# Earlier first routing pass, bias split and slot-row loads in the fused attention and MoE kernel

A Trainium2 kernel in raw Bass, reviewed for correctness before it was run.

## The reference

~~~python
import numpy as np
import jax
import jax.numpy as jnp
def _softmax(x, axis=-1):
    return jax.nn.softmax(x, axis=axis)
def _gelu(x):
    return jax.nn.gelu(x, approximate=True)
def _silu(x):
    return jax.nn.silu(x)
def _sigmoid(x):
    return jax.nn.sigmoid(x)
def _layernorm(x, axis=-1, eps=1e-05):
    m = jnp.mean(x, axis=axis, keepdims=True)
    v = jnp.var(x, axis=axis, keepdims=True)
    return (x - m) / jnp.sqrt(v + eps)
def _scatter_add(tgt, idx, src, axis=0):
    return tgt.at[idx].add(src)
def _segment_sum(src, seg, n):
    return jax.ops.segment_sum(src, seg, n)
kernel_name = 'mk_seq_postln_d1_jaxref_r8_83b021'
def setup_inputs(seed: int=0):
    np.random.seed(seed)
    _w = jnp.asarray
    def _L0_attn_setup():
        import jax, jax.numpy as jnp
        import numpy as np
        B, S, D = (4, 256, 128)
        def _xavier(key, shape):
            bound = float(np.sqrt(6.0 / (shape[0] + shape[1])))
            return jax.random.uniform(key, shape, dtype=jnp.float32, minval=-bound, maxval=bound)
        key = jax.random.key(seed)
        k0, k1, k2, k3 = jax.random.split(key, 4)
        return {'embeddings': jax.random.normal(k0, (B, S, D), dtype=jnp.float32), 'W_Q': _xavier(k1, (D, D)), 'W_K': _xavier(k2, (D, D)), 'W_V': _xavier(k3, (D, D))}
    _L0_attn_in = _L0_attn_setup()
    def _L0_ffn_setup():
        import jax, jax.numpy as jnp
        import numpy as np
        TOP_K = 2
        TEMP = 0.9
        EPS = 1e-05
        B, S, D, F, E = (2, 256, 128, 512, 8)
        def _moe_forward(x, gate_w, gate_b, w1, b1, w2, b2, ln_g, ln_b):
            logits = (x @ gate_w + gate_b) / TEMP
            topk_vals, topk_idx = jax.lax.top_k(logits, TOP_K)
            keep = jax.nn.one_hot(topk_idx, E, dtype=jnp.bool_).any(-2)
            masked = jnp.where(keep, logits, -jnp.inf)
            gate_probs = jax.nn.softmax(masked, axis=-1)
            h = jnp.einsum('bsd,edf->bsef', x, w1) + b1
            h = jax.nn.gelu(h, approximate=False)
            expert_out = jnp.einsum('bsef,efd->bsed', h, w2) + b2
            out = jnp.einsum('bse,bsed->bsd', gate_probs, expert_out)
            mu = out.mean(-1, keepdims=True)
            var = out.var(-1, keepdims=True)
            out = (out - mu) / jnp.sqrt(var + EPS) * ln_g + ln_b
            return out
        key = jax.random.key(seed)
        ks = jax.random.split(key, 4)
        scale_in = 1.0 / np.sqrt(D)
        scale_ff = 1.0 / np.sqrt(F)
        return {'x': jax.random.normal(ks[0], (B, S, D), jnp.float32), 'gate_w': jax.random.normal(ks[1], (D, E), jnp.float32) * scale_in, 'gate_b': jnp.zeros((E,), jnp.float32), 'w1': jax.random.normal(ks[2], (E, D, F), jnp.float32) * scale_in, 'b1': jnp.zeros((E, F), jnp.float32), 'w2': jax.random.normal(ks[3], (E, F, D), jnp.float32) * scale_ff, 'b2': jnp.zeros((E, D), jnp.float32), 'ln_g': jnp.ones((D,), jnp.float32), 'ln_b': jnp.zeros((D,), jnp.float32)}
    _L0_ffn_in = _L0_ffn_setup()
    _d = {'L0_attn_embeddings': _L0_attn_in['embeddings'], 'L0_attn_W_Q': _L0_attn_in['W_Q'], 'L0_attn_W_K': _L0_attn_in['W_K'], 'L0_attn_W_V': _L0_attn_in['W_V'], 'L0_ffn_gate_w': _L0_ffn_in['gate_w'], 'L0_ffn_gate_b': _L0_ffn_in['gate_b'], 'L0_ffn_w1': _L0_ffn_in['w1'], 'L0_ffn_b1': _L0_ffn_in['b1'], 'L0_ffn_w2': _L0_ffn_in['w2'], 'L0_ffn_b2': _L0_ffn_in['b2'], 'L0_ffn_ln_g': _L0_ffn_in['ln_g'], 'L0_ffn_ln_b': _L0_ffn_in['ln_b']}
    _x0 = _d['L0_attn_embeddings']
    _d['L0_attn_embeddings'] = jax.random.normal(jax.random.fold_in(jax.random.key(seed), 1), (8, 512, 128), dtype=_x0.dtype)
    del _x0
    return _d
def reference(L0_attn_embeddings, L0_attn_W_Q, L0_attn_W_K, L0_attn_W_V, L0_ffn_gate_w, L0_ffn_gate_b, L0_ffn_w1, L0_ffn_b1, L0_ffn_w2, L0_ffn_b2, L0_ffn_ln_g, L0_ffn_ln_b):
    def _L0_attn_ref(embeddings, W_Q, W_K, W_V):
        import jax, jax.numpy as jnp
        import numpy as np
        B, S, D = (4, 256, 128)
        def _xavier(key, shape):
            bound = float(np.sqrt(6.0 / (shape[0] + shape[1])))
            return jax.random.uniform(key, shape, dtype=jnp.float32, minval=-bound, maxval=bound)
        _, seq_len, d = embeddings.shape
        Q = embeddings @ W_Q
        K = embeddings @ W_K
        V = embeddings @ W_V
        scale = 1.0 / jnp.sqrt(jnp.float32(d))
        scores = jnp.einsum('bqd,bkd->bqk', Q, K) * scale
        causal = jnp.tril(jnp.ones((seq_len, seq_len), dtype=bool))
        scores = jnp.where(causal[None, :, :], scores, -jnp.inf)
        probs = jax.nn.softmax(scores, axis=-1)
        return jnp.einsum('bqk,bkd->bqd', probs, V)
    def _L0_ffn_ref(x, gate_w, gate_b, w1, b1, w2, b2, ln_g, ln_b):
        import jax, jax.numpy as jnp
        import numpy as np
        TOP_K = 2
        TEMP = 0.9
        EPS = 1e-05
        B, S, D, F, E = (2, 256, 128, 512, 8)
        def _moe_forward(x, gate_w, gate_b, w1, b1, w2, b2, ln_g, ln_b):
            logits = (x @ gate_w + gate_b) / TEMP
            topk_vals, topk_idx = jax.lax.top_k(logits, TOP_K)
            keep = jax.nn.one_hot(topk_idx, E, dtype=jnp.bool_).any(-2)
            masked = jnp.where(keep, logits, -jnp.inf)
            gate_probs = jax.nn.softmax(masked, axis=-1)
            h = jnp.einsum('bsd,edf->bsef', x, w1) + b1
            h = jax.nn.gelu(h, approximate=False)
            expert_out = jnp.einsum('bsef,efd->bsed', h, w2) + b2
            out = jnp.einsum('bse,bsed->bsd', gate_probs, expert_out)
            mu = out.mean(-1, keepdims=True)
            var = out.var(-1, keepdims=True)
            out = (out - mu) / jnp.sqrt(var + EPS) * ln_g + ln_b
            return out
        return _moe_forward(x, gate_w, gate_b, w1, b1, w2, b2, ln_g, ln_b)
    x = L0_attn_embeddings
    x = _layernorm(x + _L0_attn_ref(x, L0_attn_W_Q, L0_attn_W_K, L0_attn_W_V), axis=-1)
    x = _layernorm(x + _L0_ffn_ref(x, L0_ffn_gate_w, L0_ffn_gate_b, L0_ffn_w1, L0_ffn_b1, L0_ffn_w2, L0_ffn_b2, L0_ffn_ln_g, L0_ffn_ln_b), axis=-1)
    return x
_drawn_inputs = setup_inputs
def setup_inputs(seed=0):
    import zlib
    import numpy as np
    out = dict(_drawn_inputs(seed))
    spreads = {'L0_ffn_gate_b': (0.0, 0.1),
     'L0_ffn_b1': (0.0, 0.1),
     'L0_ffn_b2': (0.0, 0.1),
     'L0_ffn_ln_g': (1.0, 0.2),
     'L0_ffn_ln_b': (0.0, 0.1)}
    factors = {}
    for name, (base, spread) in spreads.items():
        noise = np.random.default_rng([zlib.crc32(name.encode()), seed]).standard_normal(out[name].shape)
        drawn = base * np.exp(spread * noise) if base else spread * noise
        out[name] = jnp.asarray(drawn.astype(out[name].dtype))
    for name, factor in factors.items():
        out[name] = (out[name] * factor).astype(out[name].dtype)
    return out
~~~

## The kernel before

This version passed the check below.

Parts that the change does not touch are left out, as marked.

~~~python
from contextlib import ExitStack
import concourse.bass as bass
from concourse import mybir
F32 = mybir.dt.float32
F16 = mybir.dt.float16
BF16 = mybir.dt.bfloat16
I32 = mybir.dt.int32
U32 = mybir.dt.uint32
U8 = mybir.dt.uint8
ALU = mybir.AluOpType
ACT = mybir.ActivationFunctionType
AX = mybir.AxisListType
P = 128
GROUPS = (5, 3)
UNROLL = 8
LAG = 3
W1_LAG = 3
AHEAD = 2
PAUSE = 200
TEMPERATURE = 0.9
EPS = 1e-5
BSCALE = 64.0
MASKED = -1e30
RSQRT_MAGIC = float(0x5F3759DF)
def moe_block(nc, emb, W_Q, W_K, W_V, gate_w, gate_b, w1, b1, w2, b2, ln_g, ln_b, out):
    B, S, D = emb.shape
    E, _, F = w1.shape
    TB = S // P
    NT = B * TB
    N = NT * P
    FC = F // P
    TOPK = 2
    SCALE = float(D) ** -0.5
    G = len(GROUPS)
# ... lines 35 to 40 left out
    SLOTS = sum(region[g] * E + (E - 1) * P for g in range(G))
    J = sum(group_tiles)
    MOST_TILES = max(group_tiles)
    BODIES = -(-J // UNROLL)
    LAST = J - (BODIES - 1) * UNROLL
    BOUND = group_first[1] // UNROLL
    BLOCKS = 2 * E - 1
    ROW = D + 2
    GATE, BACK = D, D + 1
    slots = nc.dram_tensor("slots", [SLOTS, ROW], F32, kind="Internal").ap()
    returned = nc.dram_tensor("returned", [TOPK * N + G * BLOCKS * P, D], F32, kind="Internal").ap()
    ctx = ExitStack()
    with ctx:
        def sb(name, shape, dt=F32):
            return ctx.enter_context(nc.sbuf_tensor(name, shape, dt))
        def sem(name):
            return ctx.enter_context(nc.semaphore(name))
# ... lines 58 to 76 left out
        OFF = [P * i * (i + 1) // 2 for i in range(TB + 1)]
# ... lines 78 to 121 left out
        LO = 32
# ... lines 123 to 127 left out
        RING = 4
# ... lines 129 to 134 left out
        Y_RING = 16
        y = x[:, 0:Y_RING, :]
        SETS = []
# ... lines 138 to 145 left out
        bank = [ctx.enter_context(nc.psum_tensor(f"bank{i}", [P, 512], F32)) for i in range(8)]
# ... lines 147 to 194 left out
        NCONST, FIRST_CONST = 14 + len(SETS), 4
        UNITS = 3
        UNIT = [(0, 1), (2,), (3,)]
# ... lines 198 to 203 left out
        LOAD_AT = group_first[1] + 14
        ADD_AT = group_first[1] + 7
        FINAL_AT = group_first[1] + 8
        UNITS_A_TILE = 2
        EARLY_TILES, LATE_TILES = (SETS[n][1] - SETS[n][0] for n in (0, 2))
        LATE_ACT = LATE_TILES // 4 * 2
        NORM_AT = ((0, 0, FINAL_AT + 7), (1, 0, FINAL_AT + 12), (0, 1, FINAL_AT + 18))
        @block.sync
        def _(sp):
# ... lines 213 to 215 left out
            def copy_rows(b):
                tiles = slice(b * TB, (b + 1) * TB)
                sp.wait_ge(xn_ready, b + 1)
                sp.dma_start(rows[:, 1, tiles, 0:D], rows[:, 0, tiles, 0:D]).then_inc(rows_copied[b], 16)
            def fill_pads(g, e, at):
                sp.dma_start(slots[bass.ds(at, P), :], empty[:, g * BLOCKS + e, :]).then_inc(padded_out[g], 16)
            def pad_rows(g):
                _, at = nc.values_load_multi_w_load_instructions(
                    pad_at[0:1, g, :], engines=[mybir.EngineType.SP], min_val=0, max_val=SLOTS - P,
                    skip_runtime_bounds_check_because="a region has room for a tile behind its last row")
                return at
            def tile_rows(first, n):
                _, at = nc.values_load_multi_w_load_instructions(
                    row_of[0:1, bass.ds(first, n)], engines=[mybir.EngineType.SP], min_val=0, max_val=SLOTS - P,
                    skip_runtime_bounds_check_because="table_link() computes a tile's first row")
                return at
            def tile_experts(first, n):
                _, e = nc.values_load_multi_w_load_instructions(
# ... lines 234 to 236 left out
            def load_w1(j, e):
                sp.wait_ge(h_psum, j - UNROLL + 1)
                sp.dma_start(w1_now[:, j % UNROLL, :], w1[bass.ds(e, 1)].rearrange("a p f -> (a p) f")).then_inc(w1_loaded[j % UNROLL], 16)
            def load_slots(s, at):
                sp.dma_start(slot_x[:, s, :], slots[bass.ds(at, P), :]).then_inc(slot_loaded[s], 16)
            def load_pair(n):
                t0, t1, _ = SETS[n]
# ... lines 244 to 261 left out
            for e in range(E):
                sp.dma_start(w1_all[:, e, :], w1[e]).then_inc(ew_loaded, 16)
                sp.dma_start(w2_all[:, e * FC * D:(e + 1) * FC * D].rearrange("p (c d) -> p c d", c=FC),
                             w2[e].rearrange("(c p) d -> p c d", p=P)).then_inc(ew_loaded, 16)
            sp.wait_ge(const_ready, NCONST)
            for g in range(G):
                first = region_0[g] + region[g] * E
                sp.dma_start(slots[first:first + (E - 1) * P, :].rearrange("(j p) w -> p j w", p=P),
                             empty[:, g * BLOCKS + E:(g + 1) * BLOCKS, :]).then_inc(emptied, 16)
            for b in range(group_b0[1]):
                copy_rows(b)
            copy_rows(group_b0[1])
            sp.wait_ge(numbers_ready, 1)
            for e, at in enumerate(pad_rows(0)):
                fill_pads(0, e, at)
            rest = list(range(group_b0[1] + 1, B))
            for b in rest[:-1]:
                copy_rows(b)
            sp.wait_ge(dispatched[0], 16 * TOPK * GROUPS[0] * TB)
            sp.wait_ge(padded_out[0], 16 * E)
            sp.wait_ge(emptied, 16 * G)
            for s, at in enumerate(tile_rows(0, UNROLL)):
                load_slots(s, at)
            copy_rows(rest[-1])
            def body(i, pads=()):
                tiles = LAST if isinstance(i, int) and i == BODIES - 1 else UNROLL
                at = tile_rows(i * UNROLL, tiles)
                late = isinstance(i, int) and i >= BOUND
                first_w1 = max(i * UNROLL - W1_LAG, BOUND * UNROLL) if late else 0
                experts = tile_experts(first_w1, i * UNROLL + tiles - W1_LAG - first_w1) if late else []
                for s in range(tiles):
                    j = i * UNROLL + s
                    sp.wait_ge(slot_read, j - (UNROLL - 1))
                    sp.sem_inc(wait_held, 1)
                    if isinstance(i, int) and j == group_first[1]:
                        sp.wait_ge(dispatched[1], 16 * TOPK * GROUPS[1] * TB)
                        sp.wait_ge(padded_out[1], 16 * E)
                    load_slots(s, at[s])
                    if late and j - W1_LAG >= BOUND * UNROLL:
                        load_w1(j - W1_LAG, experts[j - W1_LAG - first_w1])
                    if pads:
                        fill_pads(1, s, pads[s])
                    if isinstance(i, int):
                        for n, (t0, t1, g) in enumerate(SETS):
                            if g == 0 and j == LOAD_AT + 2 * n:
                                if n == 0:
                                    for r, done in enumerate(returns_of(0)):
                                        sp.wait_ge(y_returned[r], done)
                                load_pair(n)
# ... lines 311 to 314 left out
            for i in range(BOUND, BODIES):
                body(i)
            for k, e in enumerate(tile_experts(J - W1_LAG, W1_LAG)):
                load_w1(J - W1_LAG + k, e)
            for r, done in enumerate(returns_of(1)):
                sp.wait_ge(y_returned[r], done)
            for n, (t0, t1, g) in enumerate(SETS):
                if g == 1:
                    load_pair(n)
            out_p = out.rearrange("b (t p) d -> p (b t) d", p=P)
            for n, (t0, t1, _) in enumerate(SETS):
                sp.wait_ge(res_ready[n], (t1 - t0) // 2)
                sp.dma_start(out_p[:, t0:t1, :], pair[:, 1, t0:t1, :]).then_inc(stored, 16)
            sp.wait_ge(stored, 16 * len(SETS))
        @block.tensor
        def _(pe):
# ... lines 331 to 337 left out
            def project_g(b):
                pe.wait_ge(xT_ready, b + 1)
                nc.tensor.matmul(A0[:], mqk[:], xT[:], start=True, stop=True).then_inc(g_psum, 1)
            def project_v(b):
                pe.wait_ge(g_ready, b + 1)
# ... lines 343 to 380 left out
            def transpose_xn(b):
                pe.wait_ge(xn_ready, b + 1)
                if b:
                    pe.wait_ge(logits_read, b)
                    pe.wait_ge(route_read, b)
                else:
                    pe.wait_ge(b1_ready, 1)
                for t in range(TB):
                    m = nc.tensor.transpose(A1[:, t * P:(t + 1) * P], xn(b * TB + t), ident[:])
                m.then_inc(xnT_psum, 1)
            def gate(b):
# ... lines 392 to 394 left out
                for t in range(TB):
                    m = nc.tensor.matmul(A1[:, t * E:(t + 1) * E], xnT[:, t * P:(t + 1) * P], gw[:], start=True, stop=True)
                m.then_inc(logits_psum, 1)
            def prefix_sums(b):
                pe.wait_ge(both_ready, b + 1)
                where = prefix_psum
                nc.tensor.matmul(where, before[:], both[:, b % 2, :, :].rearrange("p t e -> p (t e)"), start=True, stop=False)
                for t in range(TB):
                    m = nc.tensor.matmul(where[:, (t + 1) * E:].rearrange("p (t e) -> p t e", e=E), ones_h[:],
                                         both[:, b % 2, t:t + 1, :].broadcast_to([P, TB - t, E]),
                                         start=False, stop=(t == TB - 1))
                m.then_inc(route_psum, 1)
            def step(b):
                if b < B - 1:
                    transpose_x(b + 1)
                transpose_probs(b, 0)
                transpose_probs(b, 1)
                if b < B - 1:
                    project_g(b + 1)
                if b > 1:
                    prefix_sums(b - 2)
                weigh_values(b, 0)
                transpose_probs(b, 2)
                weigh_values(b, 1)
                weigh_values(b, 2)
                if b < B - 1:
                    project_v(b + 1)
                if b:
                    transpose_xn(b - 1)
                if b < B - 1:
                    scores(b + 1)
                if b:
                    gate(b - 1)
            pe.wait_ge(const_ready, FIRST_CONST)
            pe.wait_ge(w_loaded, 48)
            nc.tensor.transpose(A1[:, 0:P], wq[:], ident[:])
            nc.tensor.transpose(A1[:, P:2 * P], wk[:], ident[:]).then_inc(wT_psum, 1)
            transpose_x(0)
            pe.wait_ge(wT_ready, 1)
            nc.tensor.matmul(A1[:, 2 * P:3 * P], wqkT[:, 0:P], wqkT[:, P:2 * P], start=True, stop=True).then_inc(m_psum, 1)
            pe.wait_ge(m_ready, 1)
            project_g(0)
# ... lines 437 to 440 left out
            for b in range(B):
                step(b)
            pe.wait_ge(ew_loaded, 16 * 2 * E)
            pe.wait_ge(const_ready, NCONST)
            pe.wait_ge(bias_ready, 5)
            pe.wait_ge(numbers_ready, 1)
# ... lines 447 to 449 left out
            def transpose_slots(i, s):
                pe.wait_ge(slot_loaded[s], i * 16 + 16)
                if not isinstance(i, int) or i or s > 1:
                    pe.wait_ge(slotT_ready, i * UNROLL + (s - 1))
                nc.tensor.transpose(psT[s % 2][:, 0:P], slot_x[:, s, 0:D], ident[:]).then_inc(slotT_psum, 1)
            def one_hot(e):
                return by_expert[:].bitcast(U8)[:, bass.ds(e[1], 2 * P)].bitcast(F16)
            def expand(i, s, late):
                pe.wait_ge(slotT_ready, i * UNROLL + (s + 1))
                if late:
                    pe.wait_ge(w1_loaded[s], (i - BOUND) * 16 + 16)
                else:
                    pe.wait_ge(w1_ready, i * UNROLL + (s + 1))
                if not isinstance(i, int) or i or s > 1:
                    pe.wait_ge(h_ready, i * UNROLL + (s - 1))
                for c in range(FC):
                    o, cols = psH[s][:, c * P:(c + 1) * P], slice(c * P, (c + 1) * P)
                    m = nc.tensor.matmul(o, w1_now[:, s, cols], slot_xT[:, s % RING, :], start=True, stop=True)
                m.then_inc(h_psum, 1)
            def contract(j, s, e):
                pe.wait_ge(h_ready, j + 1)
                if not isinstance(j, int) or j > 1:
                    pe.wait_ge(y_ready, j - 1)
                o = psY[s % 2][:, 0:D]
                nc.tensor.matmul(o, one_hot(e), bias[:], start=True, stop=False)
                for c in range(FC):
                    w2_c = w2_all[:].bitcast(U8)[:, 4 * c * D:][:, bass.ds(e[0], 4 * D)].bitcast(F32)
                    m = nc.tensor.matmul(o, h[:, s % RING, c * P:(c + 1) * P], w2_c, start=False, stop=(c == FC - 1))
                m.then_inc(y_psum, 1)
            def expert_numbers(first, n):
# ... lines 480 to 482 left out
                return [(pe.snap(k * (4 * FC * D)), pe.snap(k * (2 * P))) for k in e]
            def body(i, first=False, late=False, last=False):
                tiles = LAST if last else UNROLL
                e = expert_numbers(i * UNROLL, tiles + LAG)
                for s in range(tiles):
# ... lines 488 to 500 left out
                    if first and s == 4:
                        prefix_sums(B - 1)
            for s in range(AHEAD):
                transpose_slots(0, s)
            body(0, first=True)
            with pe.Fori(1, BOUND) as i:
                body(i)
            pe.wait_ge(numbers_ready, 2)
            with pe.Fori(BOUND, BODIES - 1) as i:
                body(i, late=True)
            body(BODIES - 1, late=True, last=True)
            e = expert_numbers(J, LAG)
            for s in range(LAG):
                contract(J - LAG + s, (J - LAG + s) % UNROLL, e[s])
        @block.scalar
        def _(act):
# ... lines 517 to 536 left out
                    act.wait_ge(negmax_ready, b * UNITS + (u + 1))
                    for i in UNIT[u]:
                        col = slice(b * TB + i, b * TB + i + 1)
                        m = nc.scalar.activation(probs[:, OFF[i]:OFF[i + 1]], score[i], ACT.Exp,
                                                 bias=negmax[:, col], accum_out=rowsum[:, col])
                    m.then_inc(probs_ready, 1)
            def copy_xT(b):
                act.wait_ge(xT_psum, b + 1)
                nc.scalar.activation(xT[:], A0[:], ACT.Copy).then_inc(xT_ready, 1)
            def gate_tanh(b):
                tiles = slice(b * TB, (b + 1) * TB)
                act.wait_ge(gap_ready, b + 1)
                nc.scalar.activation(egap[:, tiles], gap[:, tiles], ACT.Tanh, scale=0.5 / TEMPERATURE).then_inc(egap_ready, 1)
            def step(b):
                if b < B - 1:
                    copy_xT(b + 1)
                copy_probsT(b, 0)
                copy_probsT(b, 1)
                if b < B - 1:
                    copy_g(b + 1)
                if b > 1:
                    gate_tanh(b - 2)
                copy_probsT(b, 2)
                if b:
                    normalise_x(b - 1)
                if b < B - 1:
                    copy_v(b + 1)
                if b:
                    copy_xnT(b - 1)
                if b < B - 1:
                    exponentials(b + 1)
            act.wait_ge(ones_ready, 1)
            nc.scalar.activation(egap[:, 0:1], ones[:, 0:1], ACT.Exp)
            act.wait_ge(wT_psum, 1)
            nc.scalar.activation(wqkT[:], A1[:, 0:2 * P], ACT.Copy).then_inc(wT_ready, 1)
            act.wait_ge(m_psum, 1)
            nc.scalar.activation(mqk[:], A1[:, 2 * P:3 * P], ACT.Copy, scale=SCALE).then_inc(m_ready, 1)
            copy_xT(0)
            copy_g(0)
            copy_v(0)
            exponentials(0)
            for b in range(B):
                step(b)
            def expert_numbers(first, n):
                _, e = nc.values_load_multi_w_load_instructions(expert_of[0:1, bass.ds(first, n)],
# ... lines 582 to 594 left out
            def normalise(n, second, first, end):
                t0 = SETS[n][0]
                act.wait_ge(moments_ready[n], second + 1)
                for t in range(t0 + first, t0 + end, 2):
                    for k in (t, t + 1):
                        m = nc.scalar.activation(pair[:, 1, k, :], pair[:, 0, k, :], ACT.Identity,
                                                 bias=sum_shift[:, k:k + 1], scale=sum_rstd[:, k:k + 1])
                    m.then_inc(res_ready[n] if second else normed[n], 1)
            def body(i, first=False, last=False):
                tiles = LAST if last else UNROLL
                late = isinstance(i, int) and i >= BOUND
                n = tiles + AHEAD if not isinstance(i, int) or i < BOUND - 1 else tiles
                e = expert_numbers(i * UNROLL + LAG, n)
                for s in range(tiles):
                    if not late and s + AHEAD < n:
                        take_w1(s + AHEAD, e[s + AHEAD])
                    gelu(i * UNROLL + s, s, act.snap(e[s] * FC))
# ... lines 612 to 621 left out
            act.wait_ge(numbers_ready, 1)
            for s, e in enumerate(expert_numbers(LAG, AHEAD)):
                take_w1(s, e)
            normalise_x(B - 1)
            gate_tanh(B - 2)
            nc.scalar.activation(unused[:], ones[:, 0:1], ACT.Gelu)
            body(0, first=True)
            with act.Fori(1, BOUND - 1) as i:
                body(i)
            act.wait_ge(numbers_ready, 2)
            for i in range(BOUND - 1, BODIES):
                body(i, last=(i == BODIES - 1))
            for n, second, at in NORM_AT:
                done = max(0, min(2 * (J - at), EARLY_TILES))
                if done < EARLY_TILES:
                    normalise(n, second, done, EARLY_TILES)
# ... lines 638 to 643 left out
        def _(dve):
            vec = nc.vector
            def maxima(b):
                for u in range(UNITS):
                    dve.wait_ge(scores_psum, b * UNITS + (u + 1))
                    for i in UNIT[u]:
                        m = vec.reduce_max(negmax[:, b * TB + i:b * TB + i + 1], score[i], AX.X, negate=True)
                    m.then_inc(negmax_ready, 1)
            def residual(b):
# ... lines 653 to 658 left out
                    m = vec.scalar_tensor_tensor(out=z[:, t, :], in0=O[:, t * P:(t + 1) * P], scalar=rinv[:, t:t + 1],
                                                 in1=x[:, b * TB + t, :], op0=ALU.mult, op1=ALU.add)
                m.then_inc(attn_read, 1)
            def rsqrt_step(i, r, variance, tmp):
                if i == 0:
                    vec.tensor_scalar(r.bitcast(I32), variance.bitcast(I32), -0.5, RSQRT_MAGIC, ALU.mult, ALU.add)
                elif i in (1, 5):
                    vec.tensor_tensor(tmp, r, r, ALU.mult)
                elif i == 2:
                    vec.tensor_tensor(tmp, tmp, variance, ALU.mult)
                elif i == 3:
                    vec.scalar_tensor_tensor(out=tmp, in0=tmp, scalar=-10.0 / 3.0, in1=tmp, op0=ALU.add, op1=ALU.mult)
                elif i == 4:
                    vec.scalar_tensor_tensor(out=r, in0=tmp, scalar=5.0, in1=r, op0=ALU.add, op1=ALU.mult)
                elif i == 6:
                    vec.scalar_tensor_tensor(out=tmp, in0=tmp, scalar=-0.5 * 0.375 ** 3, in1=variance, op0=ALU.mult, op1=ALU.mult)
                else:
                    vec.scalar_tensor_tensor(out=r, in0=tmp, scalar=1.5 * 0.375, in1=r, op0=ALU.add, op1=ALU.mult)
            def norm_and_choose(b, norm=True, choose=True):
                c = b - 1
                ctiles, buf = slice(c * TB, (c + 1) * TB), c % 2
                if norm:
                    dve.wait_ge(attn_read, b + 1)
                    for t in range(TB):
                        vec.bn_stats(stats[:, t, :], z[:, t, :])
                if choose:
                    dve.wait_ge(logits_psum, b)
                    vec.tensor_tensor(logits[:], A1[:, 0:TB * E].rearrange("p (t e) -> p t e", t=TB),
                                      gb[:].rearrange("p (a e) -> p a e", a=1).broadcast_to([P, TB, E]), ALU.add).then_inc(logits_read, 1)
                dve.drain()
                if norm:
                    for t in range(TB):
                        vec.bn_aggr(moments[:, t, :], stats[:, t, :])
                if choose:
                    for t in range(TB):
                        vec.max(top[:, t, :], logits[:, t, :])
                dve.drain()
                if norm:
                    vec.tensor_scalar(var[:].rearrange("p (t a) -> p t a", a=1), moments[:, :, 1:2], EPS, None, ALU.add)
                if choose:
                    for t in range(TB):
                        vec.max_index(topi[:, t, :], top[:, t, :], logits[:, t, :])
                    vec.tensor_tensor(gap[:, ctiles].rearrange("p (t a) -> p t a", a=1), top[:, :, 1:2], top[:, :, 0:1],
                                      ALU.subtract).then_inc(gap_ready, 1)
                dve.drain()
                if norm:
                    rsqrt_step(0, rstd[:], var[:], square[:])
                if choose:
                    for k in range(TOPK):
                        vec.tensor_tensor(chosen[:, buf, k, :, :],
                                          expert_id[:].rearrange("p (a e) -> p a e", a=1).broadcast_to([P, TB, E]),
                                          topi[:, :, k:k + 1].broadcast_to([P, TB, E]), ALU.is_equal)
                if norm:
                    dve.drain()
                    rsqrt_step(1, rstd[:], var[:], square[:])
                if choose:
                    if not norm:
                        dve.drain()
                    vec.tensor_tensor(both[:, buf, 0:TB, :], chosen[:, buf, 0, :, :], chosen[:, buf, 1, :, :], ALU.add).then_inc(both_ready, 1)
                if norm:
                    for i in range(2, 8):
                        dve.drain()
                        rsqrt_step(i, rstd[:], var[:], square[:])
                    dve.drain()
                    vec.scalar_tensor_tensor(out=shift[:].rearrange("p (t a) -> p t a", a=1), in0=moments[:, :, 0:1], scalar=-1.0,
                                             in1=rstd[:].rearrange("p (t a) -> p t a", a=1), op0=ALU.mult, op1=ALU.mult).then_inc(rstd_ready, 1)
            ROUTE_LINKS = 4
            def route_link(b, q):
                g = 0 if b < group_b0[1] else 1
                tiles, buf = slice(b * TB, (b + 1) * TB), b % 2
                so_far = first_place[:, g, :] if b == group_b0[g] else running[:, buf, :]
                if q == 0:
                    dve.wait_ge(route_psum, b + 1)
# ... lines 732 to 738 left out
                elif q == 2:
                    vec.tensor_reduce(slot_f[:], picked_place[:].rearrange("p k (t e) -> p (k t) e", e=E), AX.X, ALU.add)
                    dve.wait_ge(egap_ready, b + 1)
                    vec.tensor_scalar(rows[:, 0, tiles, GATE], egap[:, tiles], -0.5, 0.5, ALU.mult, ALU.add)
                else:
                    vec.tensor_copy(slot_of[:, b, :], slot_f[:])
                    vec.tensor_scalar(rows[:, 1, tiles, GATE], egap[:, tiles], 0.5, 0.5, ALU.mult, ALU.add).then_inc(dispatch_ready, 1)
            TABLE_LINKS = 8
            def table_link(g, q):
# ... lines 748 to 753 left out
                elif q == 1:
                    vec.tensor_scalar(padded_i[:], count[:], float(P - 1), None, ALU.add)
                elif q == 2:
                    vec.tensor_scalar(padded_i[:], padded_i[:], -P, None, ALU.bitwise_and)
                elif q == 3:
                    vec.tensor_copy(padded[:], padded_i[:])
                elif q == 4:
                    vec.tensor_tensor_scan(ends[:], ones[0:1, :], padded[:], 0.0, ALU.mult, ALU.add)
                    vec.tensor_scalar(skip[:], padded[:], -1.0, float(region[g]), ALU.mult, ALU.add)
                elif q == 5:
                    vec.tensor_tensor(passed[:, 0:nt, :],
                                      tile_start[:, 0:nt].rearrange("p (t a) -> p t a", a=1).broadcast_to([1, nt, E]),
                                      ends[:].rearrange(by_tile, a=1).broadcast_to([1, nt, E]), ALU.is_ge)
                elif q == 6:
                    vec.tensor_reduce(passed_n[:, 0:nt], passed[:, 0:nt, :], AX.X, ALU.add)
                    vec.tensor_tensor(skipped[:, 0:nt, :], passed[:, 0:nt, :],
                                      skip[:].rearrange(by_tile, a=1).broadcast_to([1, nt, E]), ALU.mult)
                else:
                    vec.tensor_scalar(expert_of[:, LAG + j0:LAG + j0 + nt], passed_n[:, 0:nt], float(E - 1), None, ALU.min)
                    vec.tensor_reduce(skipped_n[:, 0:nt], skipped[:, 0:nt, :], AX.X, ALU.add)
                    dve.drain()
                    vec.tensor_tensor(row_of[:, j0:j0 + nt], skipped_n[:, 0:nt], tile_row[:, g, 0:nt], ALU.add).then_inc(numbers_ready, 1)
            def step(b):
                if b > 1:
                    for q in range(ROUTE_LINKS):
                        route_link(b - 2, q)
                        dve.drain()
                    if b - 2 == group_b0[1] - 1:
                        for q in range(TABLE_LINKS):
                            table_link(0, q)
                            dve.drain()
                residual(b)
                if b < B - 1:
                    maxima(b + 1)
                norm_and_choose(b, choose=b > 0)
            def split_biases():
                dve.wait_ge(bias_loaded, 32)
                low = slice(LO, LO + E)
                vec.tensor_scalar(bias_f[low, :], bias_f[low, :], BSCALE, None, ALU.mult).then_inc(bias_ready, 1)
                vec.tensor_scalar(bias[0:E, :], bias_f[0:E, :], BSCALE, None, ALU.mult).then_inc(bias_ready, 1)
                dve.wait_ge(bias_ready, 2)
                vec.tensor_copy(bias_t[low, :], bias_f[low, :]).then_inc(bias_ready, 1)
                dve.wait_ge(bias_ready, 3)
                vec.tensor_tensor(bias[low, :], bias_f[low, :], bias_t[low, :], ALU.subtract).then_inc(bias_ready, 2)
            vec.memset(both[:], 0.0)
            vec.memset(ones[:], 1.0).then_inc(ones_ready, 1)
            dve.wait_ge(ones_ready, 1)
            maxima(0)
            dve.wait_ge(b1_psum, 1)
            vec.tensor_copy(b1_cols[:], A1[:, 0:E * FC]).then_inc(b1_ready, 1)
            step(0)
            dve.wait_ge(gate_loaded, 32)
            dve.wait_ge(const_ready, NCONST)
            step(1)
            split_biases()
            for b in range(2, B):
                step(b)
            def copy_slots(j, s):
                dve.wait_ge(slotT_psum, j + 1)
                vec.tensor_copy(slot_back[:, bass.ds(j, 1)], slot_x[:, s % UNROLL, BACK:ROW])
                vec.tensor_copy(slot_gate[:, s % UNROLL:s % UNROLL + 1], slot_x[:, s % UNROLL, GATE:BACK]).then_inc(slot_read, 1)
                vec.tensor_copy(slot_xT[:, s % RING, :], psT[s % 2][:, 0:P]).then_inc(slotT_ready, 1)
            def weigh(i, s):
                dve.wait_ge(y_psum, i * UNROLL + (s + 1))
                j = i * UNROLL + s
                if j >= Y_RING:
                    dve.wait_ge(y_returned[j % Y_RING], 16 * (j // Y_RING))
                vec.tensor_scalar(y[:, j % Y_RING, :], psY[s % 2][:, 0:D], slot_gate[:, s:s + 1], None, ALU.mult).then_inc(y_ready, 1)
            def set_stats(n, first, end):
                t0 = SETS[n][0]
                for t in range(t0 + first, t0 + end):
                    vec.bn_stats(sum_stats[:, t, :], pair[:, 0, t, :])
            def set_moments(n):
                t0, t1, _ = SETS[n]
                for t in range(t0, t1):
                    vec.bn_aggr(sum_moments[:, t, :], sum_stats[:, t, :])
            def set_rstd(n, third):
# ... lines 831 to 833 left out
                if third == 0:
                    vec.tensor_scalar(var_.rearrange(one, a=1), sum_moments[:, t0:t1, 1:2], EPS, None, ALU.add)
                    dve.drain()
                for q in ((0, 1), (2, 3, 4), (5, 6, 7))[third]:
# ... lines 838 to 851 left out
            HEAD, REST = 9, 13
            EARLY_UNITS = 2 + 2 * (HEAD + REST)
            def early_unit(u):
# ... lines 855 to 863 left out
                second = u >= 2 * HEAD
                n, q = divmod(u - 2 * HEAD, REST) if second else divmod(u, HEAD)
                if second and q < 4:
                    first, end = ((0, half), (half, EARLY_TILES))[q % 2]
# ... lines 868 to 898 left out
            def late_sets():
# ... lines 900 to 917 left out
                m.then_inc(res_ready[3], (LATE_TILES - LATE_ACT) // 2)
            def body(i, first=False, last=False):
                for s in range(LAST if last else UNROLL):
                    if not last or s + AHEAD < LAST:
# ... lines 922 to 954 left out
        def _(pool):
# ... lines 956 to 961 left out
            g_.affine_select(out=ident[:], in_=ident[:], compare_op=ALU.not_equal, fill=1.0, base=0,
                             pattern=[[-1, P]], channel_multiplier=1).then_inc(const_ready, 1)
            g_.affine_select(out=mask[:], in_=mask[:], compare_op=ALU.is_ge, fill=MASKED, base=0,
                             pattern=[[-1, P]], channel_multiplier=1).then_inc(const_ready, 1)
            g_.memset(before[:], 1.0).then_inc(const_ready, 1)
            pool.wait_ge(const_ready, 3)
            g_.tensor_copy(ident_b[:], ident[:]).then_inc(const_ready, 1)
            g_.affine_select(out=before[:], in_=before[:], compare_op=ALU.is_gt, fill=0.0, base=0,
                             pattern=[[1, P]], channel_multiplier=-1).then_inc(const_ready, 1)
            g_.memset(ones_h[:], 1.0).then_inc(const_ready, 1)
            small = dict(channel_multiplier=0, allow_small_or_imprecise_dtypes=True)
            g_.iota(expert_id[:], [[1, E]], base=0, **small).then_inc(const_ready, 1)
            g_.iota(tile_start[:], [[P, MOST_TILES]], base=0, **small).then_inc(const_ready, 1)
            for k in range(G):
                g_.iota(first_place[:, k, :], [[region[k], E]], base=region_0[k], **small).then_inc(const_ready if k else made, 1)
            for k in range(G):
                g_.iota(tile_row[:, k, :], [[P, MOST_TILES]], base=region_0[k], **small).then_inc(const_ready if k else made, 1)
            for t0, t1, _ in SETS:
                g_.iota(rows[:, :, t0:t1, BACK], [[N, TOPK], [1, t1 - t0]], base=t0 * P, channel_multiplier=t1 - t0,
                        allow_small_or_imprecise_dtypes=True).then_inc(const_ready, 1)
            g_.memset(expert_of[:], 0).then_inc(const_ready, 1)
            g_.memset(bias[:], 0.0).then_inc(const_ready, 1)
            g_.memset(empty[:], 0.0).then_inc(made, 1)
            g_.memset(by_expert[:], 0.0).then_inc(made, 1)
            pool.wait_ge(made, 6)
            g_.iota(empty[:, :, BACK], [[P, G * BLOCKS]], base=TOPK * N, channel_multiplier=1,
                    allow_small_or_imprecise_dtypes=True).then_inc(const_ready, 1)
            hot = by_expert[:].rearrange("p (e m) -> p e m", e=E)
            g_.affine_select(out=hot, in_=hot, compare_op=ALU.not_equal, fill=1.0 / BSCALE, base=0,
                             pattern=[[-1, E], [0, P]], channel_multiplier=1).then_inc(made, 1)
            pool.wait_ge(made, 7)
            g_.affine_select(out=hot, in_=hot, compare_op=ALU.not_equal, fill=1.0 / BSCALE, base=-LO,
                             pattern=[[-1, E], [0, P]], channel_multiplier=1).then_inc(const_ready, 1)
            RETURNS_AHEAD = 3
            def pause(n):
                g_.memset(pause_out[:], 0.0).then_inc(paused, 1)
                pool.wait_ge(paused, n)
            def dispatch(b, t):
                for k in range(TOPK):
                    pause((b * TB + t) * TOPK + k + 1 + (RETURNS_AHEAD if b == B - 1 else 0))
                    c = k * TB + t
                    g_.indirect_dma_start(slots, bass.IndirectOffsetOnAxis(ap=slot_of[:, b, c:c + 1], axis=0),
                                          rows[:, k, b * TB + t, :], None).then_inc(dispatched[0 if b < group_b0[1] else 1], 16)
            def give_back(j):
                if j < J - 4:
                    pause(NT * TOPK + j + 1 if j >= RETURNS_AHEAD else NT * TOPK - TB * TOPK + j + 1)
                pool.wait_ge(y_ready, j + 1)
                g_.indirect_dma_start(returned, bass.IndirectOffsetOnAxis(ap=slot_back[:, j:j + 1], axis=0),
                                      y[:, j % Y_RING, :], None).then_inc(y_returned[j % Y_RING], 16)
            def add_ln_b(g):
                pool.wait_ge(dispatched[g], 16 * TOPK * GROUPS[g] * TB)
# ... lines 1013 to 1038 left out
_INS = ["L0_attn_embeddings", "L0_attn_W_Q", "L0_attn_W_K", "L0_attn_W_V", "L0_ffn_gate_w", "L0_ffn_gate_b",
        "L0_ffn_w1", "L0_ffn_b1", "L0_ffn_w2", "L0_ffn_b2", "L0_ffn_ln_g", "L0_ffn_ln_b"]
def kernel(**inputs):
# ... lines 1042 to 1047 left out
    for name in _INS:
        a = _np.ascontiguousarray(inputs[name])
        arrays[f"in_{name}_dram"] = a
        args.append(nc.dram_tensor(f"in_{name}_dram", a.shape, _mybir.dt.from_np(a.dtype), kind="ExternalInput").ap())
    shape = arrays["in_L0_attn_embeddings_dram"].shape
    args.append(nc.dram_tensor("out_0_dram", shape, _mybir.dt.float32, kind="ExternalOutput").ap())
# ... lines 1054 to 1057 left out
~~~

## The change

The change shortens the path from batch 0's gate to its dispatch. The Vector engine chooses batch 0's experts separately in step 1, then interleaves the four route links of that batch with batch 1's layer norm, and the tanh for its gates is issued earlier on the Scalar engine. For later batches the prefix sums move behind the third probability transpose, so TensorE has work while the routing masks are prepared. The bias split moves to the idle time before step 0, and SP loads the first slot-row registers before it waits for the dispatch.

~~~diff
--- before.py
+++ after.py
@@ -276,12 +276,13 @@
                 fill_pads(0, e, at)
             rest = list(range(group_b0[1] + 1, B))
             for b in rest[:-1]:
                 copy_rows(b)
+            first_rows = tile_rows(0, UNROLL)
             sp.wait_ge(dispatched[0], 16 * TOPK * GROUPS[0] * TB)
             sp.wait_ge(padded_out[0], 16 * E)
             sp.wait_ge(emptied, 16 * G)
-            for s, at in enumerate(tile_rows(0, UNROLL)):
+            for s, at in enumerate(first_rows):
                 load_slots(s, at)
             copy_rows(rest[-1])
             def body(i, pads=()):
                 tiles = LAST if isinstance(i, int) and i == BODIES - 1 else UNROLL
@@ -410,12 +411,14 @@
                 transpose_probs(b, 0)
                 transpose_probs(b, 1)
                 if b < B - 1:
                     project_g(b + 1)
-                if b > 1:
-                    prefix_sums(b - 2)
+                if b == 2:
+                    prefix_sums(0)
                 weigh_values(b, 0)
                 transpose_probs(b, 2)
+                if b > 2:
+                    prefix_sums(b - 2)
                 weigh_values(b, 1)
                 weigh_values(b, 2)
                 if b < B - 1:
                     project_v(b + 1)
@@ -551,11 +554,13 @@
                 if b < B - 1:
                     copy_xT(b + 1)
                 copy_probsT(b, 0)
                 copy_probsT(b, 1)
+                if b == 2:
+                    gate_tanh(0)
                 if b < B - 1:
                     copy_g(b + 1)
-                if b > 1:
+                if b > 2:
                     gate_tanh(b - 2)
                 copy_probsT(b, 2)
                 if b:
                     normalise_x(b - 1)
@@ -673,29 +678,35 @@
                 elif i == 6:
                     vec.scalar_tensor_tensor(out=tmp, in0=tmp, scalar=-0.5 * 0.375 ** 3, in1=variance, op0=ALU.mult, op1=ALU.mult)
                 else:
                     vec.scalar_tensor_tensor(out=r, in0=tmp, scalar=1.5 * 0.375, in1=r, op0=ALU.add, op1=ALU.mult)
-            def norm_and_choose(b, norm=True, choose=True):
+            def norm_and_choose(b, norm=True, choose=True, route=None):
                 c = b - 1
                 ctiles, buf = slice(c * TB, (c + 1) * TB), c % 2
                 if norm:
                     dve.wait_ge(attn_read, b + 1)
                     for t in range(TB):
                         vec.bn_stats(stats[:, t, :], z[:, t, :])
+                if route is not None:
+                    route_link(route, 0)
                 if choose:
                     dve.wait_ge(logits_psum, b)
                     vec.tensor_tensor(logits[:], A1[:, 0:TB * E].rearrange("p (t e) -> p t e", t=TB),
                                       gb[:].rearrange("p (a e) -> p a e", a=1).broadcast_to([P, TB, E]), ALU.add).then_inc(logits_read, 1)
                 dve.drain()
                 if norm:
                     for t in range(TB):
                         vec.bn_aggr(moments[:, t, :], stats[:, t, :])
+                if route is not None:
+                    route_link(route, 1)
                 if choose:
                     for t in range(TB):
                         vec.max(top[:, t, :], logits[:, t, :])
                 dve.drain()
                 if norm:
                     vec.tensor_scalar(var[:].rearrange("p (t a) -> p t a", a=1), moments[:, :, 1:2], EPS, None, ALU.add)
+                if route is not None:
+                    route_link(route, 2)
                 if choose:
                     for t in range(TB):
                         vec.max_index(topi[:, t, :], top[:, t, :], logits[:, t, :])
                     vec.tensor_tensor(gap[:, ctiles].rearrange("p (t a) -> p t a", a=1), top[:, :, 1:2], top[:, :, 0:1],
@@ -707,8 +718,10 @@
                     for k in range(TOPK):
                         vec.tensor_tensor(chosen[:, buf, k, :, :],
                                           expert_id[:].rearrange("p (a e) -> p a e", a=1).broadcast_to([P, TB, E]),
                                           topi[:, :, k:k + 1].broadcast_to([P, TB, E]), ALU.is_equal)
+                if route is not None:
+                    route_link(route, 3)
                 if norm:
                     dve.drain()
                     rsqrt_step(1, rstd[:], var[:], square[:])
                 if choose:
@@ -773,9 +786,9 @@
                     vec.tensor_reduce(skipped_n[:, 0:nt], skipped[:, 0:nt, :], AX.X, ALU.add)
                     dve.drain()
                     vec.tensor_tensor(row_of[:, j0:j0 + nt], skipped_n[:, 0:nt], tile_row[:, g, 0:nt], ALU.add).then_inc(numbers_ready, 1)
             def step(b):
-                if b > 1:
+                if b > 2:
                     for q in range(ROUTE_LINKS):
                         route_link(b - 2, q)
                         dve.drain()
                     if b - 2 == group_b0[1] - 1:
@@ -784,9 +797,11 @@
                             dve.drain()
                 residual(b)
                 if b < B - 1:
                     maxima(b + 1)
-                norm_and_choose(b, choose=b > 0)
+                if b == 1:
+                    norm_and_choose(1, norm=False)
+                norm_and_choose(b, choose=b > 1, route=0 if b == 1 else None)
             def split_biases():
                 dve.wait_ge(bias_loaded, 32)
                 low = slice(LO, LO + E)
                 vec.tensor_scalar(bias_f[low, :], bias_f[low, :], BSCALE, None, ALU.mult).then_inc(bias_ready, 1)
@@ -798,16 +813,15 @@
             vec.memset(both[:], 0.0)
             vec.memset(ones[:], 1.0).then_inc(ones_ready, 1)
             dve.wait_ge(ones_ready, 1)
             maxima(0)
+            dve.wait_ge(const_ready, NCONST)
+            split_biases()
             dve.wait_ge(b1_psum, 1)
             vec.tensor_copy(b1_cols[:], A1[:, 0:E * FC]).then_inc(b1_ready, 1)
             step(0)
             dve.wait_ge(gate_loaded, 32)
-            dve.wait_ge(const_ready, NCONST)
-            step(1)
-            split_biases()
-            for b in range(2, B):
+            for b in range(1, B):
                 step(b)
             def copy_slots(j, s):
                 dve.wait_ge(slotT_psum, j + 1)
                 vec.tensor_copy(slot_back[:, bass.ds(j, 1)], slot_x[:, s % UNROLL, BACK:ROW])
~~~

## The check

The check is the build for the chip, then a run in the instruction-level simulator with its race detector on. The run must end, and the outputs must be finite and agree with the reference within bounds. The ways it can end:

A. it passes
B. a data race: two accesses to the same memory (SBUF, PSUM or DRAM) that nothing orders, a PSUM bank conflict among them
C. a semaphore race: a wait that different increments can meet, or an increment or clear that is not ordered with a wait and can change what the wait sees
D. deadlock or hang: instructions wait on each other for ever, whether the build finds the cycle, the simulator stops, or the run times out
E. NaN or inf turns up in an output or on the way
F. wrong values: finite, but they differ from the reference by more than the check allows
G. a read of memory that was never written or still holds another tile's data, or an access out of bounds
H. the build refuses the kernel: no space, an operand or instruction that the hardware rules do not allow, or a check of the builder such as low-precision accumulation
I. the chip stops the program with an error

## The review, before the run

**Cross-engine cycle at batch 0 (least trusted).** In step 1 the Vector engine now runs `route_link(0, 0)`, which waits for `route_psum` 1. TensorE raises that only in its step 2, in `prefix_sums(0)`.

- TensorE must first finish step 1. `gate(0)` needs `xn_ready` 1, which comes from `rstd_ready` of Vector step 0.
- In step 2 it then needs `transpose_x(3)`, `transpose_probs(2, 0)`, `transpose_probs(2, 1)` and `project_g(3)`.
- Those need `exponentials(2)`, hence `maxima(2)`, which Vector step 1 issues before `norm_and_choose`. They also need `copy_xT(3)`, the first work of Scalar step 2.
- `both_ready` 1 comes from the separate `norm_and_choose(1, norm=False)`, already issued before the wait. Had choose and route stayed in one call, `both_ready` would come after the wait, and that would hang.

`route_link(0, 2)` waits for `egap_ready` 1. `gate_tanh(0)` needs `gap_ready` 1, raised in the choose pass. On Scalar it follows `copy_probsT(2, 1)`, well before `normalise_x(1)`, which needs this Vector step's `rstd_ready`. No cycle.

**Later batches.** Vector step b (b > 2) starts with `route_link(b-2)`. TensorE now reaches that prefix after `weigh_values(b, 0)` and `transpose_probs(b, 2)`. These need Scalar copies and the residual of step b-1, nothing from Vector step b. `gate_tanh(b-2)` needs `gap_ready` b-1, finished in step b-1. Safe.

**Coverage and counts.** Batch 0 is routed in step 1, and batches 1 to 5 in steps 3 to 7; the tail is untouched. Choose runs once for c = 0 in step 1, then once per step. `gap_ready`, `both_ready`, `logits_read` and `route_read` keep their totals. `table_link(0)` still runs at b = 6 because group 0 has five batches.

**PSUM.** `transpose_xn(b)` waits for `logits_read` and `route_read` before overwriting A1, which suggests `prefix_psum` lies in that bank; its definition is not shown. Logits were read before `both_ready`. `copy_xnT` finished before `gate`. `transpose_xn(1)` still waits for `route_read` 1. The prefix group opens and closes without interruption, so its `start=True` cannot damage a partial sum.

**Vector hazards.** A `dve.drain()` follows each interleaved link, as in the old loop. `chosen` and `both` are separated by the `if not norm: dve.drain()` line. Step 2 now begins with `residual(2)` and no drain, as step 1 already did after step 0. `rstd` and `shift` are overwritten only after `logits_psum` 1, which implies that `normalise_x(0)` has read them.

**Double buffers.** `both` and `chosen` for c = 2 reuse half 0 in step 3. `route_link(0)` and its prefix ended in step 1. Later batches have the same distance as before.

**Bias split.** `const_ready` NCONST now precedes it, so Pool's `bias` memset is ordered before the Vector writes. The increments count 14 + len(SETS), and no visible Pool constant waits for another engine. `bias_ready` still totals 5. The bias loads are not shown; they should be among SP's unconditional opening loads. Delaying `b1_ready` delays `transpose_xn(0)`, and A1 stays untouched until then. `expert_id`, `before`, `ones_h` and `first_place` are covered by the same earlier wait.

**SP.** `first_rows` reads `row_of` after `numbers_ready` 1, whose increment is on the `row_of` write itself. The table for group 1 writes other columns. The slot loads remain behind `dispatched[0]`, `padded_out[0]` and `emptied`. Eight row registers live across three waits, which is less than `body` holds.

**Numerics.** No operand or formula changes. Earlier dispatch still follows `dispatch_ready`, and `rows` columns GATE, BACK and 0:D are disjoint.

The remaining risk is in hidden lines: the bank behind `prefix_psum`, the issue point of the bias loads, and any aliasing of `bias_f` or `bias_t`.

Chances: A 0.88, B 0.04, C 0.01, D 0.04, E 0.005, F 0.01, G 0.005, H 0.01, I 0.

Forecast: A

## The result

The version passed the check. It also gave the right result on a Trainium2 chip.

## An earlier try

An earlier version of this change deadlocked:

~~~text
DeadlockException: Deadlock detected!
simulate(): machine quiescent with 28 timeline(s) still parked — deadlock:
  core 0 I-1263: parked on DeviceAcquire { device: Engine { engine: PE, component: WAIT_STAGE }, role: OTHER, parts: DeviceParts { mask: 65535, mode: 0 } }
  core 0 I-1263: parked on SemWait { wait: SyncWait { sync_type: semaphore, id: 148, ant_name: Some("both_ready"), wait_mode: sem_ge_imm, wait_value: Some(1), wait_reg: None }, receive_overhead_ns: 29 }
  core 0 I-1264: parked on DeviceAcquire { device: Engine { engine: PE, component: WAIT_STAGE }, role: OTHER, parts: DeviceParts { mask: 65535, mode: 0 } }
  core 0 I-1265: parked on DeviceAcquire { device: Engine { engine: PE, component: WAIT_STAGE }, role: OTHER, parts: DeviceParts { mask: 65535, mode: 0 } }
  core 0 I-1266: parked on DeviceAcquire { device: Engine { engine: PE, component: WAIT_STAGE }, role: OTHER, parts: DeviceParts { mask: 65535, mode: 0 } }
  core 0 I-1267: parked on DeviceAcquire { device: Engine { engine: PE, component: WAIT_STAGE }, role: OTHER, parts: DeviceParts { mask: 65535, mode: 0 } }
[cut]
~~~

From that version to this one:

~~~diff
--- before.py
+++ after.py
@@ -406,19 +406,19 @@
                                          start=False, stop=(t == TB - 1))
                 m.then_inc(route_psum, 1)
             def step(b):
                 if b < B - 1:
                     transpose_x(b + 1)
                 transpose_probs(b, 0)
                 transpose_probs(b, 1)
                 if b < B - 1:
                     project_g(b + 1)
-                if b == 1:
+                if b == 2:
                     prefix_sums(0)
                 weigh_values(b, 0)
                 transpose_probs(b, 2)
                 if b > 2:
                     prefix_sums(b - 2)
                 weigh_values(b, 1)
                 weigh_values(b, 2)
                 if b < B - 1:
                     project_v(b + 1)
@@ -549,21 +549,23 @@
             def gate_tanh(b):
                 tiles = slice(b * TB, (b + 1) * TB)
                 act.wait_ge(gap_ready, b + 1)
                 nc.scalar.activation(egap[:, tiles], gap[:, tiles], ACT.Tanh, scale=0.5 / TEMPERATURE).then_inc(egap_ready, 1)
             def step(b):
                 if b < B - 1:
                     copy_xT(b + 1)
                 copy_probsT(b, 0)
                 copy_probsT(b, 1)
+                if b == 2:
+                    gate_tanh(0)
                 if b < B - 1:
                     copy_g(b + 1)
-                if b > 1:
+                if b > 2:
                     gate_tanh(b - 2)
                 copy_probsT(b, 2)
                 if b:
                     normalise_x(b - 1)
                 if b < B - 1:
                     copy_v(b + 1)
                 if b:
                     copy_xnT(b - 1)
                 if b < B - 1:
~~~

## Which parts matter

Each of these was run through the same check:

- the change without its part at lines 280 to 283 (from `sp.wait_ge(dispatched[0], 16 * TOPK * GROUPS[0] * TB)`) of the kernel before: passed the check
- the change without its part at lines 414 to 557 (from `if b > 1:`) of the kernel before: passed the check
- the change without its part at lines 788 to 809 (from `norm_and_choose(b, choose=b > 0)`) of the kernel before: deadlocked ("DeadlockException: Deadlock detected! / simulate(): machine quiescent with 34 timeline(s) still parked — deadlock: /   core 0 I-1362: parked on DeviceAcquire { device: Engine { engine: PE, component: WAIT_STAGE }, role: OTHER, parts: DeviceParts { mask: 65535, mode: 0 } }")

## Why

**The new wait in Vector step 1.** `norm_and_choose(b, choose=b > 1, route=0 if b == 1 else None)` makes the Vector engine wait for `route_psum` 1 inside step 1. TensorE raises it in `prefix_sums(0)`, which stands in its step 2 under `if b == 2:`. What TensorE visibly needs before that point comes earlier than the wait:

- `both_ready` 1 comes from `norm_and_choose(1, norm=False)`, the call before the one that waits.
- `scores(2)` and `gate(0)` close TensorE step 1.
- `exponentials(2)` needs `negmax_ready`, raised by `maxima(b + 1)` before either choose call.
- `project_g(3)` needs `copy_xT(3)`, the first item of Scalar step 2.

**The earlier try shows a place that is too early.** It had `if b == 1:` for `prefix_sums(0)`, and TensorE parked on `both_ready` with wait value 1, which is `pe.wait_ge(both_ready, b + 1)` for batch 0.

In code order, that call stood before `weigh_values` and before `gate(b - 1)` in TensorE step 1. The increment of `both_ready` follows `dve.wait_ge(logits_psum, b)` on the Vector engine, and `gate(0)`, at the end of the same TensorE step, raises `logits_psum`. TensorE therefore waited for a result that needed its own later instruction.

The same repair moved `gate_tanh(0)` ahead of `copy_g(b + 1)`. The run without the part at lines 414 to 557 has the old `gate_tanh` place and the old prefix place, and it passed. So the deadlock went away because of the move to step 2, not because of the tanh. That run also shows that the later prefix sums need not move for correctness.

**Two calls instead of one.** In `norm_and_choose`, `route_link(route, 0)` stands before the code that raises `both_ready`. If batch 0 were chosen and routed in one call, the Vector engine would wait for `route_psum` 1 while TensorE waited for `both_ready` 1 (not run).

**The Scalar engine.** `route_link(0, 2)` waits for `egap_ready` 1, and `rstd_ready` for batch 1 comes after it. In Scalar step 2, `gate_tanh(0)` stands before `normalise_x(b - 1)`, at both its old and its new place. Behind `normalise_x(1)` it would close a cycle through this Vector step if `normalise_x(1)` waits for that `rstd_ready`, as it should; its lines are left out (not run).

**Routing exactly once.** `if b > 2:` drops batch 0 from the loop's start, and step 1 supplies it. The run without lines 788 to 809 kept `if b > 2:` but lost the `route=0` call, so batch 0 was never routed, and it deadlocked.

The likely chain starts in TensorE step 2, where `transpose_xn(1)` waits for `route_read` 1. The first remaining route link is for batch 1 and waits for `route_psum` 2. `prefix_sums(1)` raises that in TensorE step 3, behind the parked transpose. The printed line shows only parked TensorE, and the increment of `route_read` is left out, so this chain is an inference.

**Vector hazards.** Every interleaved link is followed by a `dve.drain()`, as in the old loop. With `norm=False`, `if not norm: dve.drain()` still stands between `chosen` and `both`. The next writer of half 0 is batch 2 in step 3, after `route_link(0, 0)` has seen that the prefix sums finished.

**Bias split and slot rows.** `dve.wait_ge(const_ready, NCONST)` still comes before `split_biases()`, so Pool's `g_.memset(bias[:], 0.0)` is ordered first. The visible Pool constants wait only on `const_ready` and `made`. `first_rows` stays behind `sp.wait_ge(numbers_ready, 1)`, and the version without that part passed too.

**Not settled.** No run isolates the bias split, because it was left out only together with the step 1 call. The bank of `prefix_psum` and the issue of the bias loads are not shown; only the passing runs speak for them.

## On a chip

This version also gave the right result on a Trainium2 chip. Nothing shown says whether the simulator's check covers stale data between dependent Vector instructions: the Trainium skill's VectorE page says the automatic pipeline flush does not make a same-engine read-after-write safe, so the explicit `dve.drain()` between the links matters. That one chip run covers every timing is supported by nothing shown.

## The review in hindsight

The forecast was right. The deciding step put the wait for `route_psum` 1 in Vector step 1 against `prefix_sums(0)` in TensorE step 2, and found that "`both_ready` 1 comes from the separate `norm_and_choose(1, norm=False)`, already issued before the wait." The earlier try's log shows TensorE parked on that same wait for `both_ready` 1, there because the prefix sum stood ahead of `gate(0)`. The check that `gate_tanh(0)` precedes `normalise_x(1)` ruled out another possible cycle.

One argument is thin: "The prefix group opens and closes without interruption, so its `start=True` cannot damage a partial sum." That protects the prefix group's own sum. The Trainium skill's PSUM page says the first matmul of a group clears bits over the whole bank in the quadrants it writes. The moved call therefore also needs no other group to be open in that bank, and the review did not argue this.

## What to carry to other kernels

When a wait moves to an earlier step on one engine, list in code order everything its producer must pass first, and check that none of it comes from behind the moved wait or from behind the producer's own wait. The earlier try deadlocked because a prefix sum stood ahead of the gate that feeds it on the same engine. When work for one trip is taken out of a loop, check that it is still issued exactly once: with the condition changed to `if b > 2:` and the replacement call missing, the kernel deadlocked.
